# A change to a kernel

A Trainium2 kernel in raw Bass. Each change is traced through the code before it is run; then its result is given, and at the end why.

## The inputs

From the reference program:

~~~python
kernel_name = 'mk_decoder_postln_d2_seqx_r8_7eb2ee'
~~~

The reference program's inputs, by name, type and shape:

~~~text
x: float32 [8, 128, 256]
ctx_2048: float32 [8, 128, 256]
mask_Bx1xSxS_fk0: float32 [8, 1, 128, 128]
L0_attn_w_qkv: float32 [3072, 256]
L0_attn_w_out: float32 [256, 2048]
L0_attn_q_norm_w: float32 [64]
L0_attn_k_norm_w: float32 [64]
L0_xattn_Wq: float32 [256, 256]
L0_xattn_Wk: float32 [256, 256]
L0_xattn_Wv: float32 [256, 256]
L0_xattn_Wo: float32 [256, 256]
L0_xattn_gate: float32 [1, 32, 1, 1]
L0_ffn_gate_w: float32 [16, 256]
L0_ffn_w_gate: float32 [16, 176, 256]
L0_ffn_w_up: float32 [16, 176, 256]
L0_ffn_w_down: float32 [16, 256, 176]
L1_attn_W_qkv: float32 [768, 256]
L1_attn_b_qkv: float32 [768]
L1_attn_W_out: float32 [256, 256]
L1_attn_b_out: float32 [256]
L1_xattn_Wq: float32 [256, 256]
L1_xattn_bq: float32 [256]
L1_xattn_Wkv: float32 [256, 512]
L1_xattn_bkv: float32 [512]
L1_xattn_Wp: float32 [256, 256]
L1_xattn_bp: float32 [256]
L1_ffn_gate_w: float32 [256, 768]
L1_ffn_up_w: float32 [256, 768]
L1_ffn_down_w: float32 [768, 256]
L1_ffn_gate_scale: float32 [768]
L1_ffn_up_scale: float32 [768]
L1_ffn_down_scale: float32 [256]
~~~

## The kernel

This version passes the check below. Parts that the changes do not touch are left out, as marked.

~~~python
from contextlib import ExitStack
import numpy as np
import concourse.bass as bass
from concourse import mybir
F32 = mybir.dt.float32
BF16 = mybir.dt.bfloat16
FP8 = mybir.dt.float8e4
U32 = mybir.dt.uint32
I16 = mybir.dt.int16
FP16 = mybir.dt.float16
ALU = mybir.AluOpType
ACT = mybir.ActivationFunctionType
X = mybir.AxisListType.X
REDUCE_ABSMAX = bass.bass_isa.ReduceOp.absmax
P = 128
TILES = 8
D = 256
KD = D // P
H0, KV0, HD0 = 32, 8, 64
HX, HDX = 32, 8
H1, HD1 = 16, 16
E, F, TOPK = 16, 176, 6
EF = E * F
FB = EF // P
I1 = 768
IB = I1 // P
PAD = 32
STK = 64
GH = 4
ROUND = float(3 << 22)
LN_EPS, RMS_EPS = 1e-5, 1e-6
LN255 = float(np.log(255.0))
FP8_MAX = 240.0
HB = [3] * 6 + [4]
HB0 = [sum(HB[:j]) for j in range(len(HB))]
RING = 16 * P
# ... lines 37 to 43 stand in the diff
    def __init__(self, keys):
        self.at = {key: n for n, key in enumerate(keys)}
        self.count = len(keys)
        assert len(self.at) == self.count
    def done(self, tile, key):
        return self.at[key] + 1
MIXED = [("x", 0), ("a", 0), ("x", 1), ("a", 1), ("x", 2), ("a", 2), ("x", 3), ("a", 3), ("x", 4), ("x", 5), ("x", 6),
         ("x", 7)]
LAST = TILES - 1
def phase(b):
    return [(kind, b if kind == "x" else b + 1, 2 * i + j) for kind, i in MIXED
            if (b >= 0 if kind == "x" else b < LAST) for j in range(2)]
def set_steps(b):
    groups = phase(b)
    return {n: groups.index(("x", b, 4 * n + 3)) + 3 for n in range(4)} if b >= 0 else {}
O0_AT = {16: 0, 17: 1, 18: 2, 24: 3}
OUT0_AT = {s: range(2 * s - 40, 2 * s - 38) for s in range(20, 26)}
AFTER = {0: [("x1",)], 1: [("qkx",)], 2: [("vx",)], 3: [("k",), ("qk", 0), ("qk", 1)],
         4: [("qk", 2), ("qk", 3), ("h", 0)], 5: [("q0",), ("d", 0)], 6: [("q1",), ("h", 1)], 7: [("kT",), ("d", 1)],
         8: [("q2",), ("h", 2), ("qT", 0)], 9: [("d", 2)], 10: [("q3",), ("h", 3), ("qT", 1)], 11: [("d", 3)],
         12: [("v",), ("h", 4), ("qT", 2)], 13: [("d", 4)], 14: [("qT", 3)],
         15: [("h", 5), ("d", 5), ("c",), ("h", 6)]}
AFTER_DVE = {1: [("rx",)], 2: [("vx",)], 3: [("r", 0)], 4: [("s", 0), ("x", 0)], 5: [("r", 1)],
             6: [("s", 1), ("x", 1)], 7: [("r", 2)], 8: [("s", 2), ("x", 2)], 9: [("r", 3)],
             10: [("s", 3), ("x", 3)], 11: [("r", 4)], 12: [("s", 4), ("x", 4)], 13: [("v",)], 14: [("x", 5)]}
PROJ = ["k", "q0", "q1", "q2", "q3", "v"]
OWN, NEXT_BUT_ONE = ("h", "d"), ("k", "q0", "q1", "q2", "q3", "v", "kT", "qT", "r", "s")
def mixed(b):
    return b < LAST
def beside_expert(b, e, table):
    return [(what, *j) for what, *j in table.get(e, [])
            if what in OWN or (b + 2 if what in NEXT_BUT_ONE else b + 1) < TILES]
OPENING_TURNS = [("k0", 0, 0), ("k0", 0, 1), ("q0", 0, 0), ("ak", 0, 0), ("ak", 0, 1), ("q0", 0, 1), ("p", "a", 0, 0),
                 ("p", "a", 0, 1), ("q0", 0, 2), ("p", "a", 0, 2), ("p", "a", 0, 3), ("o0", 0, 0), ("q0", 0, 3),
# ... lines 78 to 80 left out
OPENING_PROJECTIONS = [("k", 0), ("q0", 0), ("v", 0), ("q1", 0), ("ck", 0), ("cv", 0), ("q2", 0), ("q3", 0), ("k", 1),
                       ("q0", 1), ("q1", 1), ("k2", 0), ("v2", 0), ("q2", 1), ("qkx", 0), ("q3", 1), ("vx", 0),
# ... lines 83 to 111 left out
def projections0():
    keys = list(OPENING_PROJECTIONS)
    for b in range(TILES):
# ... lines 115 to 119 left out
        for e in range(E):
            for what, *j in beside_expert(b, e, AFTER):
                if what in PROJ:
                    keys.append((what, m))
                elif what in ("qkx", "vx"):
# ... lines 125 to 148 left out
def transposes1():
    keys = []
    for i in range(STEPS_A):
        p, s, q, r = at_a(i)
        keys += [("x3", p), ("o1", q), ("qs", r)]
        keys += [("p", None if s is None else G1 * s + g) for g in (0, 1)] + [("x4", q), ("qk0", p)]
        keys += [("p", None if s is None else G1 * s + g) for g in (2, 3)] + [("qk1", p)]
# ... lines 156 to 168 left out
assert ROUND_FROM + len(PIECES) <= STEPS_A
def head0(g, i):
    return 8 * (g // 2) + g % 2 + 2 * i
def headx(g, i):
    return 4 * (4 * (g // 4) + i) + g % 4
def head1(g, i):
    return 4 * i + g
# ... lines 176 to 201 left out
class Lane:
    def __init__(self, sem, i, xinT, qk_pad, qkT, v_wide, att, attT, x4T, q2, stack, max2, x6):
        self.i = i
        self.xinT, self.qk_pad, self.qkT, self.v_wide = xinT, qk_pad, qkT, v_wide
        self.v = v_wide[:, 0:H1 * (HD1 + 1)].rearrange("p (h d) -> p h d", h=H1)
# ... lines 207 to 209 left out
def decoder(nc, a, mid, keys_dram, values_dram, out, debug=6):
    ctx = ExitStack()
    with ctx:
        def sb(name, shape, dt=F32):
            return ctx.enter_context(nc.sbuf_tensor(name, shape, dt))
# ... lines 215 to 218 left out
        w_qkv0 = sb("w_qkv0", [P, KD, (H0 + 2 * KV0) * HD0])
        w_out0 = sb("w_out0", [P, H0 * HD0 // P, D])
# ... lines 221 to 274 left out
        rope_q = sb("rope_q", [P, 2, HD0])
        rope_k = sb("rope_k", [P, 2, HD0])
        rope_x = sb("rope_x", [P, 2, 2, HDX])
        tanh_gate = sb("tanh_gate", [P, HX])
        neg_half = sb("neg_half", [P, 8])
        keys2T = sb("keys2T", [P, 2, HT, H1 // 2, P], BF16)
        over = Region(keys2T[:].rearrange("p o a b c -> p (o a b c)").bitcast(F32))
        w_kv2 = over.take(KD, 2 * D)
        b_kv2 = over.take(2 * D)
        key_stack = over.take(H1, STK, dt=BF16)
        key_stackT = over.take(8, P, dt=BF16)
        value_tile = over.take(D)
        kf, kq, r1, r2 = (over.take(D) for _ in range(4))
        key_scale = over.take(2, H1)
        vals2 = sb("vals2", [P, TILES, D], BF16)
        v_scale = sb("v_scale", [P, D])
        xin = sb("xin", [P, D])
        xinT = sb("xinT", [P, KD, P])
        ctxT = sb("ctxT", [P, KD, P])
        mask_in = sb("mask_in", [P, P])
        xa, xb, xc = (sb(n, [P, D]) for n in ("xa", "xb", "xc"))
        xaT, xbT = (sb(n, [P, KD, P]) for n in ("xaT", "xbT"))
        xT = {0: xinT, 1: xaT, 2: xbT}
        res = sb("res", [P, D])
        stats = sb("stats", [P, 6])
        mean_var = sb("mean_var", [P, 2])
        rstd = sb("rstd", [P, 1])
        carrier = sb("carrier", [P, 1])
        big = sb("big", [P, 2 * HX * PAD])
        bigT = sb("bigT", [P, FB, P])
        squares = sb("squares", [P, 2, 512])
        ropes = sb("ropes", [P, 3, 512])
        mean_sq = sb("mean_sq", [P, 2, 8])
        rms = sb("rms", [P, 2, 8])
# ... lines 309 to 317 stand in the diff
        recips = sb("recips", [P, 2, 32])
        recips0 = sb("recips0", [P, 2, GH])
        heads_words = w_out0[:].rearrange("p a b -> p (a b)")
        q0T = heads_words[:, 0:16 * P].rearrange("p (a b) -> p a b", a=16)
        k0T = heads_words[:, 16 * P:24 * P].rearrange("p (a b) -> p a b", a=8)
        first_q0T = opening_words[:, 0:16 * P].rearrange("p (a b) -> p a b", a=16)
        first_k0T = opening_words[:, 16 * P:24 * P].rearrange("p (a b) -> p a b", a=8)
        second_q = opening_words[:, 24 * P:40 * P]
# ... lines 326 to 332 stand in the diff
        router = sb("router", [P, 7, 20])
        oT = squares
        o_back = ropes[:, 0:2, :]
        vals2_words = vals2[:].rearrange("p a b -> p (a b)").bitcast(F32)
        th = vals2_words[:, 0:XB * F].rearrange("p (a b) -> p a b", a=XB)
        v_recip = vals2_words[:, XB * F:XB * F + D]
        hid = probs[:].rearrange("p a b -> p (a b)")
        hT = bigT[:, 16:22, :]
        stack = big[:, 1536:1536 + H1 * STK // 2].bitcast(BF16).rearrange("p (h d) -> p h d", h=H1)
        ps_s = ps("ps_s", [P, 2, 512])
        ps_o = ps("ps_o", [P, 2, 512])
        ps_t = ps("ps_t", [P, 2, 512])
        ps_p = ps("ps_p", [P, 2, 512])
        def score_bank(at):
            if at < KV0:
                return ps_s[:, at % 2, :]
            return (ps_p if at // 2 % 2 else ps_s)[:, at % 2, :]
        ps_e = [ps_s[:, 0, :], ps_s[:, 1, :], ps_o[:, 1, :]]
        ps_d = ps_o[:, 0, :]
        def sliding_bank(t, g):
            return ps_o[:, 1 if t else g % 2, :]
        def out0_bank(t):
            return ps_o[:, 1, 0:D] if t else ps_s[:, 0, 0:D]
        def q_place(t, j):
            return (second_q if t == 1 else big)[:, 512 * j:512 * (j + 1)]
        def turned_heads(t):
            return (q0T, k0T) if t else (first_q0T, first_k0T)
        def shared_scores(u):
            return (ps_s, ps_o, ps_t)[u % 3]
        def block_banks(b):
            return ps_s if b % 2 == 0 else ps_o
        def last_sums(d):
            return (ps_t if d < HT + 2 else block_banks(2 * IB - 2))[:, d % 2, 0:D]
# ... lines 366 to 374 left out
        ld_w = {n: sem(f"ld_{n}") for n in ("k0", "q0", "v0", "q123", "ctx0", "att0", "moe", "down0", "l1", "scales1", "ffn", "down1")}
# ... lines 376 to 405 left out
        gate_up = sem("gate_up")
        tanhed = sem("tanhed")
        hidden = sem("hidden")
        downed = sem("downed")
        mid_stored = sem("mid_stored")
        L0, L1 = Layer(sem, "0", T0, P0), Layer(sem, "1", T1, P1)
        N0 = Norms(sem, "0", res, stats, mean_var, rstd)
        taken1 = sem("taken1")
        q2_ready = sem("q2_ready")
        s2 = sem("s2")
        maxed2 = sem("maxed2")
        max2_ready = sem("max2_ready")
        exp2 = sem("exp2")
        round2 = sem("round2")
        out2 = sem("out2")
        turned2 = [sem(f"turned2_{i}") for i in range(TURNS)]
        heads_2 = sem("heads_2")
        ld_swapped = [sem(f"ld_swapped{t}") for t in range(TILES)]
        oq_turned = sem("oq_turned")
        oq_taken = sem("oq_taken")
        out2_done = sem("out2_done")
        x5_turned = sem("x5_turned")
        second5 = sem("second5")
        parts5 = sem("parts5")
        first5 = sem("first5")
        rest5 = sem("rest5")
        gate_up1 = sem("gate_up1")
        gated1 = sem("gated1")
        tanhed1 = sem("tanhed1")
        fused = sem("fused")
        ffirst = sem("ffirst")
        frest = sem("frest")
        fsecond = sem("fsecond")
# ... lines 439 to 445 stand in the diff
            return ap.bitcast(BF16).rearrange("p (h d) -> p h d", h=H1)
        def flat(ap):
            return ap.rearrange("p a b -> p (a b)")
        def region(t):
            return Region(t[:].rearrange("p a b -> p (a b)"))
        freed, outs, keys, dups = region(w_out0), region(w_outx), region(akT), Region(kdup[:].rearrange(
            "p a b c -> p (a b c)"))
        free = region(bigT)
        lanes = [
            Lane(sem, 0, xinT=xinT[:], qk_pad=pads(big[:, 0:2 * H1 * PAD]), qkT=bigT[:, 0:8, :],
                 v_wide=rest.take(nv1), att=att[:], attT=attT[:], x4T=xaT[:], q2=rest.take(D), stack=stack,
                 max2=rest.take(2, H1), x6=xc[:]),
            Lane(sem, 1, xinT=outs.take(KD, P), qk_pad=pads(v_all[:, 0:2 * H1 * PAD]),
                 qkT=bigT[:, 8:16, :], v_wide=rest.take(nv1), att=dups.take(D), attT=dups.take(KD, P),
                 x4T=outs.take(KD, P), q2=rest.take(D), stack=stack_of(keys.take(H1 * STK // 2)),
                 max2=rest.take(2, H1), x6=free.take(D))]
        ffn_down = flat(ropes[:])
        x5p = freed.take(3, KD, TILES * P, dt=BF16)
        homes = [Region(keys2T[:].rearrange("p o a b c -> p (o a b c)").bitcast(F32)), Region(turn_words),
                 Region(flat(w_qkv1))]
        fusep = [homes[b // 5].take(3, HALF, dt=BF16) for b in range(2 * IB)]
        tmp5 = free.take(LANES, D)
        first_words = w_qkv0[:].rearrange("p a b -> p (a b)").bitcast(BF16)
        swapped = [first_words[:, 8 * P * t:8 * P * (t + 1)] for t in range(5)]
        swapped += [free.take(8 * P, dt=BF16) for _ in range(5, TILES)]
        tts, gs, fuse, tmpf = squares, ropes[:, 0:2, :], probs[:, 0:2, :], probs[:, 2:4, :]
# ... lines 472 to 478 stand in the diff
        ld_mid = [sem(f"ld_mid{i}") for i in range(XINS)]
        def lane_of(t):
            return lanes[t % LANES]
        def group_tile(G):
            return G // G1, G % G1
        def tile_bank(n):
            return ps_p[:, L1.p.at["av", n] % 2, 0:D]
        def turned_tile(n):
            return tile_bank(n).rearrange("p (k n) -> p k n", k=KD)
        def tmp_tile(n):
            return tmp5[:, n % LANES, :].rearrange("p (k n) -> p k n", k=KD)
        def att2(t):
            return stackTs[:, t].bitcast(F32)[:, 0:D]
        block = ctx.enter_context(nc.Block())
        def heads(ap, n):
            return ap.rearrange("p (h d) -> p h d", h=n)
        def row(name, n):
            return a[name].rearrange("(o n) -> o n", o=1).broadcast_to([P, n])
        def two(name):
            return a[name].rearrange("(k p) n -> p k n", p=P)
        @block.sync
        def _(sp):
            sp.dma_start(ident[:], a["ident"]).then_inc(ld_ident, 16)
            nq = H0 * HD0
            sp.dma_start(w_qkv0[:, :, nq:nq + 512], two("wT_qkv0")[:, :, nq:nq + 512]).then_inc(ld_w["k0"], 16)
            sp.dma_start(xinT[:], a["xT"][0]).then_inc(ld_xT, 16)
            sp.wait_ge(ld_const, 16 * 7)
            for name, at, end in (("q0", 0, 512), ("v0", nq + 512, nq + 1024), ("q123", 512, nq)):
                sp.dma_start(w_qkv0[:, :, at:end], two("wT_qkv0")[:, :, at:end]).then_inc(ld_w[name], 16)
            sp.dma_start(ctxT[:], a["ctxT"][0]).then_inc(ld_ctx, 16)
            for t, src in ((w_x[:, :, D:2 * D], two("L0_xattn_Wk")), (w_x[:, :, 2 * D:3 * D], two("L0_xattn_Wv"))):
                sp.dma_start(t, src).then_inc(ld_w["ctx0"], 16)
            sp.dma_start(w_kv2, two("L1_xattn_Wkv")).then_inc(ld_kv2, 16)
# ... lines 512 to 524 left out
            for b in range(-1, TILES):
                n, m = b + 1, b + 2
                if n < TILES:
                    if b >= 0:
                        sp.wait_ge(L0.masked, n * GX)
                        sp.dma_start(mask_in[:], a["mask"][n]).then_inc(ld_mask, 16)
                        sp.wait_ge(L0.scores, G0.done(0, ("a", n, KV0 - 1)))
# ... lines 532 to 555 left out
                if b < 0:
                    sp.wait_ge(L0.scores, KV0)
# ... lines 558 to 593 left out
            sp.wait_ge(L1.scores, TILES * G1)
# ... lines 595 to 610 left out
            for t in range(TILES):
                sp.wait_ge(N6.x_ready, t + 1)
                sp.dma_start(out[t], lane_of(t).x6).then_inc(lane_of(t).stored, 16)
# ... lines 614 to 616 left out
        def _(pool):
            nc.gpsimd.memset(neg_half[:], -0.5).then_inc(pool_prep, 1)
            nc.gpsimd.memset(v_all[:], 1.0).then_inc(pool_prep, 1)
# ... lines 620 to 652 left out
            for u in range(TILES * H1):
                t, h = u // H1, u % H1
                q2s, max2 = q2ss[:, t], lane_of(t).max2
# ... lines 656 to 664 left out
        def _(act):
            act.dma_start(squares[:, 1, 0:HD0], row("L0_attn_k_norm_w", HD0)).then_inc(ld_const, 16)
            act.dma_start(rope_k[:], a["rope_k"]).then_inc(ld_const, 16)
            act.dma_start(squares[:, 0, 0:HD0], row("L0_attn_q_norm_w", HD0)).then_inc(ld_const, 16)
# ... lines 669 to 672 left out
            act.dma_start(tanh_gate[:], row("gate", HX)).then_inc(ld_gate, 16)
# ... lines 674 to 678 left out
            def sums_evac(b, n):
# ... lines 680 to 682 left out
                nc.scalar.activation(oT[:, n % 2, :], ps_o[:, 0, :], ACT.Copy).then_inc(oT_ready, 1)
# ... lines 684 to 829 left out
            def exps(s, pair):
                for G in (G1 * s + 2 * pair, G1 * s + 2 * pair + 1):
                    act.wait_ge(L1.shifted, G + 1)
                    nc.scalar.activation(probs[:, G % 4, :], probs[:, G % 4, :], ACT.Exp, scale=HD1 ** -0.5)\
                        .then_inc(L1.exped, 1)
            def probs_turned(s, pair):
                for G in (G1 * s + 2 * pair, G1 * s + 2 * pair + 1):
                    if G >= 2:
                        act.wait_ge(L1.summed, G - 1)
                    turned("p", G, probsT[:, G % 2, :])
            for i in range(STEPS_A):
                p, s, q, r = at_a(i)
                if p is not None:
                    turned("x3", p, lane_of(p).xinT, D)
                if q is not None:
                    turned("o1", q, lane_of(q).attT, D)
# ... lines 846 to 850 left out
                if q is not None:
                    turned("x4", q, lane_of(q).x4T, D)
                if s is not None:
                    exps(s, 1)
                if p is not None:
                    turned("qk0", p, lane_of(p).qkT[:, 0:4, :])
                if s is not None:
                    probs_turned(s, 1)
                if p is not None:
                    turned("qk1", p, lane_of(p).qkT[:, 4:8, :])
            def oq_take(n):
                act.wait_ge(oq_turned, n + 1)
                nc.scalar.activation(flat(lane_of(n).attT), tile_bank(n), ACT.Copy).then_inc(oq_taken, 1)
# ... lines 864 to 869 left out
            for u in range(TILES * H1):
# ... lines 871 to 875 left out
                nc.scalar.activation(n2[:, u % TURNS], flat(shared_scores(u)[:]),
                                     ACT.Exp, scale=q2s[:, 0, h:h + 1], bias=lane_of(t).max2[:, 1, h:h + 1],
# ... lines 878 to 927 left out
        def _(dve):
# ... lines 929 to 938 left out
            half = HD0 // 2
            for t, wrow in ((rope_q, squares[:, 0, 0:HD0]), (rope_k, squares[:, 1, 0:HD0])):
                step(nc.vector.tensor_tensor(t[:, 0, :], t[:, 0, :], wrow, ALU.mult))
                step(nc.vector.tensor_tensor(t[:, 1, 0:half], t[:, 1, 0:half], wrow[:, half:HD0], ALU.mult))
                step(nc.vector.tensor_tensor(t[:, 1, half:HD0], t[:, 1, half:HD0], wrow[:, 0:half], ALU.mult))
# ... lines 944 to 983 left out
            def group_step(groups, s):
                now, ahead = groups[s] if s < len(groups) else None, groups[s - 1] if s else None
                def scores_of(at):
                    return heads(score_bank(at), GH)
                if now:
                    at = G0.at[now]
                    p = heads(probs[:, at % 4, :], GH)
                    dve.wait_ge(L0.scores, at + 1)
                    if is_masked(now):
                        if at >= 4:
                            dve.wait_ge(L0.trans, T0.done(0, ("p", *GROUPS0[at - 4])))
                        nc.vector.tensor_tensor(p, scores_of(at), mask_in[:].unsqueeze(1).broadcast_to([P, GH, P]),
                                                ALU.add).then_inc(L0.masked, 1)
                if ahead:
                    last = G0.at[ahead]
                    q = heads(probs[:, last % 4, :], GH)
# ... lines 1000 to 1002 left out
                    nc.vector.tensor_tensor(q, q if is_masked(ahead) else scores_of(last),
                                            row_max[:, last % 4, :].unsqueeze(2).broadcast_to([P, GH, P]),
# ... lines 1005 to 1010 left out
            half = HD0 // 2
            def rotate(t, c):
# ... lines 1013 to 1022 left out
                nc.vector.tensor_tensor(t1, src, table[:, 0, :].unsqueeze(1).broadcast_to([P, 8, HD0]), ALU.mult)
                nc.vector.tensor_tensor(t2[:, :, 0:half], src[:, :, half:HD0],
                                        table[:, 1, 0:half].unsqueeze(1).broadcast_to([P, 8, half]), ALU.mult)
                link(nc.vector.tensor_tensor(t2[:, :, half:HD0], src[:, :, 0:half],
                                             table[:, 1, half:HD0].unsqueeze(1).broadcast_to([P, 8, half]),
# ... lines 1028 to 1032 left out
                nc.vector.tensor_scalar(mean_sq[:, (t * 5 + c) % 2, :], mean_sq[:, (t * 5 + c) % 2, :], 1.0 / HD0, RMS_EPS,
                                        ALU.mult, ALU.add).then_inc(msq, 1)
            def scale_heads(t, c):
# ... lines 1036 to 1039 left out
                r = rms[:, (t * 5 + c) % 2, :].unsqueeze(2).broadcast_to([P, 8, HD0])
# ... lines 1041 to 1050 left out
            def out0_norm(t, g):
                dve.wait_ge(L0.summed, G0.done(0, ("a", t, g)))
                o = heads(sliding_bank(t, g), GH)
                if g >= 2:
                    dve.wait_ge(out0_ready, t * KV0 + g - 1)
                r = recips0[:, g % 2, :]
                link(nc.vector.reciprocal(r, o[:, :, HD0]))
                nc.vector.tensor_tensor(heads(big[:, 512 * (g // 2):512 * (g // 2 + 1)], 8)[:, g % 2::2, :],
                                        o[:, :, 0:HD0], r.unsqueeze(2).broadcast_to([P, GH, HD0]), ALU.mult)\
                    .then_inc(out0_ready, 1)
            def sums_taken(b, n):
# ... lines 1062 to 1066 left out
                dst = dst[:, HDX * h0:HDX * (h0 + 16)].rearrange("p (i j d) -> p j i d", i=4, j=4)
                link(nc.vector.reciprocal(r, o[:, :, :, HDX]))
                if n >= 2:
                    link(nc.vector.tensor_tensor(r, r, gate, ALU.mult))
                nc.vector.tensor_tensor(dst, o[:, :, :, 0:HDX], r.unsqueeze(3).broadcast_to([P, 4, 4, HDX]),
# ... lines 1072 to 1086 left out
            def rotate_x(n):
                hh = HDX // 2
# ... lines 1089 to 1091 left out
                src = bank(L0, ("qkx", n)).rearrange("p (s h d) -> p s h d", s=2, h=HX)
                t1 = ropes[:, 0, :].rearrange("p (s h d) -> p s h d", s=2, h=HX)
                t2 = ropes[:, 1, :].rearrange("p (s h d) -> p s h d", s=2, h=HX)
                for s in range(2):
                    nc.vector.tensor_tensor(t1[:, s], src[:, s], rope_x[:, 0, s, :].unsqueeze(1)
                                            .broadcast_to([P, HX, HDX]), ALU.mult)
                    nc.vector.tensor_tensor(t2[:, s, :, 0:hh], src[:, s, :, hh:HDX], rope_x[:, 1, s, 0:hh].unsqueeze(1)
                                            .broadcast_to([P, HX, hh]), ALU.mult)
                    ins = nc.vector.tensor_tensor(t2[:, s, :, hh:HDX], src[:, s, :, 0:hh], rope_x[:, 1, s, hh:HDX]
                                                  .unsqueeze(1).broadcast_to([P, HX, hh]), ALU.mult)
                ins.then_inc(L0.proj_taken, 1)
                dve.wait_ge(L0.proj_taken, P0.done(0, ("qkx", n)))
                nc.vector.tensor_tensor(qk_pad[:, :, 0:HDX], heads(ropes[:, 0, :], 2 * HX),
                                        heads(ropes[:, 1, :], 2 * HX), ALU.add).then_inc(qkx_ready, 1)
# ... lines 1106 to 1133 left out
            def per_head(i):
                return key_scale[:, i, :].unsqueeze(2).broadcast_to([P, H1, HD1])
# ... lines 1136 to 1178 left out
            def beside_experts(b):
# ... lines 1180 to 1184 left out
                if following:
                    take(("ck", n), ak_pad[:, :, 0:HDX], HX)
                    take(("cv", n), avx[:, :, 0:HDX], HX)
# ... lines 1188 to 1201 left out
                for e in range(E):
# ... lines 1203 to 1213 left out
                    for what, *j in beside_expert(b, e, AFTER_DVE):
# ... lines 1215 to 1218 left out
                        elif what == "vx":
                            take(("vx", n), vx[:, :, 0:HDX], HX)
# ... lines 1221 to 1233 left out
            def take_v(t):
                take(("v", t), v0[:, :, 0:HD0], KV0)
# ... lines 1236 to 1238 left out
            def pair_shifted(pair):
                for g in (2 * pair, 2 * pair + 1):
                    dve.wait_ge(L0.scores, g + 1)
                    nc.vector.tensor_reduce(row_max[:, g % 4, :], heads(score_bank(g), GH), X, ALU.max)\
                        .then_inc(L0.maxed, 1)
                for g in (2 * pair, 2 * pair + 1):
# ... lines 1245 to 1247 left out
                    nc.vector.tensor_tensor(heads(probs[:, g % 4, :], GH), heads(score_bank(g), GH),
                                            row_max[:, g % 4, :].unsqueeze(2).broadcast_to([P, GH, P]),
# ... lines 1250 to 1253 left out
            def opening():
# ... lines 1255 to 1261 left out
                take(("ck", 0), ak_pad[:, :, 0:HDX], HX)
                take(("cv", 0), avx[:, :, 0:HDX], HX)
# ... lines 1264 to 1292 left out
                take(("vx", 0), vx[:, :, 0:HDX], HX)
# ... lines 1294 to 1341 left out
            def shift_pair(s, pair):
                for G in (G1 * s + 2 * pair, G1 * s + 2 * pair + 1):
                    psum, m = heads(ps_s[:, G % 2, :], GH), row_max[:, G % 4, :]
                    dve.wait_ge(L1.scores, G + 1)
                    nc.vector.tensor_reduce(m, psum, X, ALU.max).then_inc(L1.maxed, 1)
                    if G >= 4:
                        dve.wait_ge(L1.trans, L1.t.done(0, ("p", G - 4)))
                    dve.wait_ge(L1.maxed, G + 1)
                    nc.vector.tensor_tensor(heads(probs[:, G % 4, :], GH), psum,
                                            m.unsqueeze(2).broadcast_to([P, GH, P]), ALU.subtract)\
                        .then_inc(L1.shifted, 1)
            def take(q):
                lane = lane_of(q)
                o1 = ps_o[:, q % 2, 0:H1 * (HD1 + 1)].rearrange("p (a m d) -> p m a d", a=4, d=HD1 + 1)
                r1x = recips[:, q % 2, 0:H1].rearrange("p (m a) -> p m a", a=4)
                dve.wait_ge(L1.summed, G1 * q + G1)
                link1(nc.vector.reciprocal(r1x, o1[:, :, :, HD1]))
                nc.vector.tensor_tensor(lane.att.rearrange("p (m a d) -> p m a d", a=4, d=HD1), o1[:, :, :, 0:HD1],
                                        r1x.unsqueeze(3).broadcast_to([P, H1 // 4, 4, HD1]), ALU.mult)\
                    .then_inc(taken1, 1)
            def add_bias(p, i):
                lane, name = lane_of(p), ("q1", "k1", "v1")[i]
                dst = lane.v[:, :, 0:HD1] if i == 2 else lane.qk_pad[:, H1 * i:H1 * (i + 1), 0:HD1]
# ... lines 1365 to 1367 left out
            def queries(q):
                lane, q2s = lane_of(q), q2ss[:, q]
# ... lines 1370 to 1373 left out
                link1(nc.vector.tensor_scalar(q2, q2, HD1 ** -0.5, None, ALU.mult))
# ... lines 1375 to 1377 left out
                link1(nc.vector.tensor_tensor(heads(q2, H1), heads(q2, H1), q2s[:, 1, :].unsqueeze(2)
                                              .broadcast_to([P, H1, HD1]), ALU.mult))
# ... lines 1380 to 1385 left out
            for i in range(STEPS_A):
# ... lines 1387 to 1401 left out
                if p is not None:
                    if p < LANES:
                        link1(nc.vector.memset(lane_of(p).v_wide, 1.0))
# ... lines 1405 to 1417 left out
            def take_shared(t):
# ... lines 1419 to 1421 left out
                nc.vector.scalar_tensor_tensor(heads(att2(t), H1), heads(bank(L1, key, D), H1), float(1 << 24),
                                               r.unsqueeze(2).broadcast_to([P, H1, HD1]), ALU.mult, ALU.mult)\
# ... lines 1424 to 1444 left out
            for u in range(TILES * H1):
                t, h = u // H1, u % H1
                max2 = lane_of(t).max2
# ... lines 1448 to 1477 left out
            def out6(d):
                dve.wait_ge(lane_of(d).stored, 16 * (d // LANES) + 16)
                norm_out(N6, d, lane_of(d).x6)
# ... lines 1481 to 1523 left out
        def _(pe):
# ... lines 1525 to 1535 left out
            def transpose(L, key, src, nblocks, bf=False, fill=0, ready=None):
# ... lines 1537 to 1539 left out
                dense(ps_t[:, t % 2, :], fill)
# ... lines 1541 to 1548 left out
            def dense(bank, count):
                for _ in range(count):
                    nc.tensor.matmul(bank.rearrange("p (a b) -> p a b", a=4), ident_b[:],
                                     ident_b[:].unsqueeze(1).broadcast_to([P, 4, P]), start=True, stop=True)
            def pair_scores(first):
                kind, t, g = first
                at = G0.at[first]
                if at < KV0:
# ... lines 1557 to 1563 left out
                        pe.wait_ge(L0.shifted, at - 2)
                if kind == "a":
                    for j in range(2):
                        nc.tensor.matmul(heads(score_bank(at + j), GH), ident_b[:],
                                         mask_window[:].unsqueeze(1).broadcast_to([P, GH, P]), start=True, stop=False)
                for i in range(GH):
                    for j in range(2):
                        h = g + j
                        if kind == "a":
                            rows = slice(HD0 * (h % 2), HD0 * (h % 2) + HD0)
                            qT, kT = turned_heads(t)
                            q, k = qT[rows, head0(h, i) // 2, :], kT[rows, head0(h, i) // 4, :]
                        else:
                            rows = slice(PAD * (h % 4), PAD * (h % 4) + HDX)
                            place = headx(h % GX, i) // 4
                            q, k = qkT[rows, place, :], (qkT[:, 8:16, :] if h < GX else akT)[rows, place, :]
                        ins = nc.tensor.matmul(score_bank(at + j)[:, i * P:(i + 1) * P], q, k, start=kind == "x",
                                               stop=kind == "x" or i == GH - 1)
                        if i == GH - 1:
                            ins.then_inc(L0.scores, 1)
            def group_sum(L, b, g, dst, v):
                pe.wait_ge(L.trans_taken, L.t.done(0, ("p", g)))
                for i in range(GH):
                    ins = nc.tensor.matmul(dst(i), probsT[:, g % 2, i * P:(i + 1) * P], v(i), start=True, stop=True)
                ins.then_inc(L.summed, 1)
            def head_sums(group):
                kind, t, g = group
                at = G0.at[group]
                if kind == "a":
                    if t or g >= 2:
                        pe.wait_ge(out0_ready, t * KV0 + (g if t else g - 1))
                elif g % 4 == 0 and t * 4 + g // 4:
                    pe.wait_ge(oT_ready, t * 4 + g // 4)
                taken(L0, ("p", *group))
# ... lines 1598 to 1612 stand in the diff
            def padded(ap, first):
                return ap[:, first:first + 4, :].rearrange("p a b -> p (a b)")
            nq = H0 * HD0
            def project_in(t, key):
                col = {"k": nq, "v": nq + 512}.get(key)
                pe.wait_ge(ld_xT, t * 16 + 16)
                project(L0, (key, t), xT[0], w_qkv0, 512 * int(key[1]) if col is None else col, 512)
            def project_qkx(n):
                taken(L0, ("x1", n))
                project(L0, ("qkx", n), xT[1], w_x, 0, 2 * D)
            def ak_transposes(n):
                pe.wait_ge(L0.proj_taken, P0.done(0, ("ck", n)))
                for i in range(2):
                    transpose(L0, ("ak", n, i), lambda q: padded(ak_pad, 16 * i + 4 * q), 4)
            def qk_transposes(n, j):
                pe.wait_ge(qkx_ready, n + 1)
                transpose(L0, ("qk", n, j), lambda i: padded(qk_pad, 16 * j + 4 * i), 4)
            def c_transposes(n):
                pe.wait_ge(c_stack, n + 1)
                for half in range(2):
                    transpose(L0, ("c", n, half), lambda i: key_stack[:, 8 * half + 2 * i:8 * half + 2 * i + 2]
                              .rearrange("p a b -> p (a b)"), 4, bf=True)
            def k0_transposes(t):
                pe.wait_ge(normed, t * 5 + 1)
                for j in range(2):
                    transpose(L0, ("k0", t, j), lambda i: kdup[:, 4 * j + i].rearrange("p a b -> p (a b)"), 4)
            def q0_transposes(t, j):
                pe.wait_ge(normed, t * 5 + j + 2)
                transpose(L0, ("q0", t, j), lambda i: q_place(t, j)[:, i * P:(i + 1) * P], 4)
            def sums_back(b, n):
                transpose(L0, ("b", b, n), lambda j: oT[:, n % 2, j * P:(j + 1) * P], 4,
                          ready=(oT_ready, b * 4 + n + 1))
            def o0_turn(n, j):
                pe.wait_ge(out0_ready, n * KV0 + 2 * j + 2)
                transpose(L0, ("o0", n, j), lambda i: big[:, (4 * j + i) * P:(4 * j + i + 1) * P], 4)
            def out0(n, blocks):
                if blocks[0] == 0:
                    if n:
                        pe.wait_ge(out0_ready, n * KV0 + KV0)
                    else:
                        pe.wait_ge(L0.shifted, KV0)
# ... lines 1654 to 1669 left out
            def heads_phase(b):
# ... lines 1671 to 1674 left out
                for s in range(len(groups) + 3):
# ... lines 1676 to 1686 left out
                    if s < 2 and b in (0, LAST):
                        pe.wait_ge(L0.trans_taken, T0.at["p", *groups[0]])
                        dense(ps_t[:, 0, :], 3)
# ... lines 1690 to 1695 left out
                    if 2 <= s < len(groups) + 2:
                        group = groups[s - 2]
                        at = G0.at[group]
                        transpose(L0, ("p", *group), lambda i: probs[:, at % 4, i * P:(i + 1) * P], GH,
# ... lines 1700 to 1706 left out
            def beside_experts(b):
# ... lines 1708 to 1719 left out
                else:
                    dense(ps_s[:, 0, :], 5)
# ... lines 1722 to 1728 left out
                else:
                    dense(ps_s[:, 0, :], 8)
# ... lines 1731 to 1734 left out
                for e in range(E):
# ... lines 1736 to 1744 left out
                    for what, *j in beside_expert(b, e, AFTER):
# ... lines 1746 to 1752 left out
                            x_transpose(("x1", n), xa)
                        elif what == "qkx":
                            project_qkx(n)
                        elif what == "vx":
                            project(L0, ("vx", n), xT[1], w_x, 2 * D, D)
                        elif what == "qk":
                            qk_transposes(n, j[0])
                        elif what == "h":
                            pe.wait_ge(hidden, b * E + h_ready(j[0]) + 1)
                            transpose(L0, ("h", b, j[0]), lambda i: hid[:, (HB0[j[0]] + i) * P % RING:]
                                      [:, 0:P], HB[j[0]])
                        elif what == "d":
                            down_batch(b, j[0])
                        elif what == "c":
                            c_transposes(n)
            def pair_sums(pair):
                head_sums(("a", 0, 2 * pair))
                head_sums(("a", 0, 2 * pair + 1))
            def probs_transposes(g):
                transpose(L0, ("p", "a", 0, g), lambda i: probs[:, g % 4, i * P:(i + 1) * P], GH,
                          ready=(L0.exped, g + 1))
            def opening():
                pe.wait_ge(ld_w["k0"], 16)
                project_in(0, "k")
                pe.wait_ge(ld_w["q0"], 16)
                project_in(0, "q0")
                pe.wait_ge(ld_w["v0"], 16)
                project_in(0, "v")
                pe.wait_ge(ld_w["q123"], 16)
                project_in(0, "q1")
                k0_transposes(0)
                q0_transposes(0, 0)
                pe.wait_ge(ld_ctx, 16)
# ... lines 1786 to 1791 stand in the diff
                project_in(0, "q2")
                ak_transposes(0)
                project_in(0, "q3")
                q0_transposes(0, 1)
                probs_transposes(0)
                taken(L0, ("q0", 0, 1))
                pair_scores(("a", 0, 2))
                probs_transposes(1)
                pair_sums(0)
                project_in(1, "k")
                q0_transposes(0, 2)
                probs_transposes(2)
                taken(L0, ("q0", 0, 2))
                pair_scores(("a", 0, 4))
                probs_transposes(3)
                pair_sums(1)
                o0_turn(0, 0)
                project_in(1, "q0")
                q0_transposes(0, 3)
                probs_transposes(4)
                taken(L0, ("q0", 0, 3))
                pair_scores(("a", 0, 6))
                probs_transposes(5)
                pair_sums(2)
                o0_turn(0, 1)
                project_in(1, "q1")
                pe.wait_ge(ld_kv2, 16 * 2)
                project(L0, ("k2", 0), ctxT, w_kv2, 0, D)
                probs_transposes(6)
                probs_transposes(7)
                pair_sums(3)
                o0_turn(0, 2)
                out0(0, range(0, 12))
# ... lines 1825 to 1835 left out
                project(L0, ("vx", 0), xT[1], w_x, 2 * D, D)
                for j in range(4):
                    qk_transposes(0, j)
                project_in(1, "v")
                q0_transposes(1, 2)
                c_transposes(0)
                q0_transposes(1, 3)
            opening()
            for b in range(TILES):
                heads_phase(b)
                beside_experts(b)
            down_batch(LAST, len(HB) - 1)
            pe.wait_ge(hidden, E * TILES)
            pe.wait_ge(L0.trans_taken, T0.count)
            pe.wait_ge(ld_w["l1"], 16 * 9)
            def turn(key, n, src, nblocks, bf=False):
                transpose(L1, (key, n), src, nblocks, bf=bf)
            def turned(key, n):
                pe.wait_ge(L1.trans_taken, L1.t.done(0, (key, n)))
            def causal_scores(s, pair):
                lane, G = lane_of(s), G1 * s + 2 * pair
                if G:
                    pe.wait_ge(L1.shifted, G)
                for j in range(2):
                    nc.tensor.matmul(heads(ps_s[:, j, :], GH), ident_b[:],
                                     mask_causal[:].unsqueeze(1).broadcast_to([P, GH, P]), start=True, stop=False)
                for n in range(GH):
                    for j in range(2):
                        g = 2 * pair + j
                        rows, at = slice(PAD * g, PAD * g + HD1), head1(g, n) // 4
                        ins = nc.tensor.matmul(ps_s[:, j, n * P:(n + 1) * P], lane.qkT[rows, at, :],
                                               lane.qkT[rows, 4 + at, :], start=False, stop=n == GH - 1)
                        if n == GH - 1:
                            ins.then_inc(L1.scores, 1)
            def causal_turns(s, pair):
                for G in (G1 * s + 2 * pair, G1 * s + 2 * pair + 1):
# ... lines 1872 to 1881 stand in the diff
                    turned("qk1", s)
                    causal_scores(s, 0)
                if p is not None:
                    pe.wait_ge(ld_mid[p % XINS], 16 * (p // XINS) + 16)
                    turn("x3", p, lambda k: xins[p % XINS][:, k * P:(k + 1) * P], KD)
                if q is not None:
                    pe.wait_ge(taken1, q + 1)
                    turn("o1", q, lambda k: lane_of(q).att[:, k * P:(k + 1) * P], KD)
                if r is not None:
                    pe.wait_ge(q2_ready, r + 1)
                    turn("qs", r, lambda n: lane_of(r).stack[:, 2 * n:2 * n + 2, :].rearrange("p a b -> p (a b)"), 8,
                         bf=True)
                if p is not None:
                    turned("x3", p)
                    project(L1, ("q1", p), lane_of(p).xinT, w_qkv1, 0, D)
                if q is not None:
                    turned("o1", q)
                    project(L1, ("out1", q), lane_of(q).attT, w_out1, 0, D)
                if s is not None:
                    causal_turns(s, 0)
                if p is not None:
                    project(L1, ("k1", p), lane_of(p).xinT, w_qkv1, D, D)
                if s is not None:
                    causal_scores(s, 1)
                    if s == 0:
                        pe.wait_ge(L0.proj_taken, P0.done(0, ("down", LAST)))
                    if s >= 2:
                        pe.wait_ge(taken1, s - 1)
                    pe.wait_ge(L1.proj_taken, L1.p.done(0, ("v1", s)))
                    causal_sums(s, 0)
                if p is not None:
                    project(L1, ("v1", p), lane_of(p).xinT, w_qkv1, 2 * D, D)
                if q is not None:
                    pe.wait_ge(N4.x_ready, q + 1)
                    turn("x4", q, lambda k: x4s[:, q, k * P:(k + 1) * P], KD)
                if p is not None:
                    pe.wait_ge(L1.proj_taken, L1.p.done(0, ("q1", p)))
                    turn("qk0", p, lambda n: padded(lane_of(p).qk_pad, 4 * n), 4)
                if s is not None:
                    causal_turns(s, 1)
                if q is not None:
                    turned("x4", q)
                    project(L1, ("q2", q), lane_of(q).x4T, w_q2, 0, D)
                if p is not None:
                    pe.wait_ge(L1.proj_taken, L1.p.done(0, ("k1", p)))
                    turn("qk1", p, lambda n: padded(lane_of(p).qk_pad, 16 + 4 * n), 4)
# ... lines 1928 to 1931 left out
            pe.wait_ge(L1.shifted, TILES * G1)
# ... lines 1933 to 1939 left out
            def out_project(n):
                pe.wait_ge(oq_taken, n + 1)
                for k in range(KD):
                    ins = nc.tensor.matmul(tile_bank(n), lane_of(n).attT[:, k, :], w_p2[:, k, :], start=(k == 0),
# ... lines 1944 to 1965 left out
            for u in range(HEADS + SUM_LAG):
                if u < HEADS:
# ... lines 1968 to 1977 left out
                    for n in range(2):
                        r = slice(STK * n, STK * n + 3 * HD1)
# ... lines 1980 to 1982 left out
                if u >= SUM_LAG:
# ... lines 1984 to 1991 left out
                    for n in range(TILES):
                        ins = nc.tensor.matmul(ps_p[:, av % 2, h * HD1:(h + 1) * HD1],
                                               n2T[:, v % TURNS, n * P:(n + 1) * P].bitcast(FP16),
                                               vals2[:, n, h * HD1:(h + 1) * HD1].bitcast(FP16), start=(n == 0),
# ... lines 1996 to 2044 left out
def constants():
# ... lines 2046 to 2056 left out
    c["rope_k"] = tables(HD0)
    c["rope_q"] = (tables(HD0) * np.float32(HD0 ** -0.5)).astype(np.float32)
    x = tables(HDX)
    c["rope_x"] = np.stack([x * np.float32(HDX ** -0.5), x], 2).astype(np.float32)
    return c
def lay_out(inputs):
# ... lines 2063 to 2070 left out
    arrays["gate"] = np.ascontiguousarray(g["L0_xattn_gate"].reshape(HX))
# ... lines 2072 to 2099 left out
~~~

## The check

Each version is built for the chip and then run in the instruction-level simulator with its race detector on. The run must end, and the outputs must be finite and agree with the reference within bounds. A version can fail by a data race, a semaphore race, a deadlock, NaN or inf, wrong values, a read of memory that it has not written, or a refusal by the build. The simulator fills memory that was never written with NaN and refuses most reads of bytes that still belong to an earlier tile.

## Change 1, to the kernel above

~~~diff
--- before.py
+++ after.py
@@ -37,7 +37,6 @@
 XB = 3
 FBS = [2, 2, 1, 1]
 FB0 = [sum(FBS[:j]) for j in range(len(FBS))]
-WIDE = 128
 GX = HX // GH
 G1 = H1 // GH
 class Order:
@@ -309,9 +308,8 @@
         kdup = sb("kdup", [P, KV0, 2, HD0])
         akT = sb("akT", [P, KV0, P])
         nv0, nvx = KV0 * (HD0 + 1), HX * (HDX + 1)
-        v_all = sb("v_all", [P, nv0 + 2 * nvx + WIDE])
-        v0_wide, vx_wide, avx_wide = v_all[:, 0:], v_all[:, nv0:], v_all[:, nv0 + nvx:]
-        v0 = v0_wide[:, 0:KV0 * (HD0 + 1)].rearrange("p (h d) -> p h d", h=KV0)
+        v_all = sb("v_all", [P, nv0 + 2 * nvx])
+        v0 = v_all[:, 0:KV0 * (HD0 + 1)].rearrange("p (h d) -> p h d", h=KV0)
         probs = sb("probs", [P, 4, 512])
         probsT = sb("probsT", [P, 2, 512])
         row_max = sb("row_max", [P, 4, GH])
@@ -326,7 +324,7 @@
         qk_pad = big[:, 0:2 * HX * PAD].rearrange("p (h d) -> p h d", d=PAD)
         qkT = bigT[:, 0:16, :]
         ak_pad = kdup[:].rearrange("p a b c -> p (a b c)").rearrange("p (h d) -> p h d", d=PAD)
-        vx, avx = (w[:, 0:HX * (HDX + 1)].rearrange("p (h d) -> p h d", h=HX) for w in (vx_wide, avx_wide))
+        vx, avx = (v_all[:, nv0 + i * nvx:nv0 + (i + 1) * nvx].rearrange("p (h d) -> p h d", h=HX) for i in range(2))
         o0T = [bigT[:, 8:12, :], bigT[:, 12:16, :], bigT[:, 16:20, :], bigT[:, 0:4, :]]
         att = sb("att", [P, D])
         attT = sb("attT", [P, KD, P])
@@ -439,7 +437,7 @@
         fparts = sem("fparts")
         last_down = sem("last_down")
         scaled_scales = sem("scaled_scales")
-        nv1 = H1 * (HD1 + 1) + WIDE - HD1 - 1
+        nv1 = H1 * (HD1 + 1)
         def pads(ap):
             return ap.rearrange("p (h d) -> p h d", d=PAD)
         def stack_of(ap):
@@ -472,7 +470,6 @@
         N4, N5, N6 = (Norms(sem, f"_{n}", *zip(*((r, rest.take(6), rest.take(2), rest.take(1)) for r in pair)))
                       for n, pair in ((4, (res[:], dups.take(D))), (5, (xa[:], dups.take(D))),
                                       (6, (free.take(D), free.take(D)))))
-        assert nv1 >= (H1 - 1) * (HD1 + 1) + WIDE
         for used in (rest, freed, outs, keys, dups, free, *homes):
             assert used.at <= used.ap.shape[-1]
         xins = [xin[:], flat(ctxT[:]), xin2]
@@ -1598,15 +1595,13 @@
                 for i in range(GH):
                     turned_probs = probsT[:, at % 2, i * P:(i + 1) * P]
                     if kind == "a":
-                        ins = nc.tensor.matmul(sliding_bank(t, g)[:, i * WIDE:(i + 1) * WIDE], turned_probs,
-                                               wide(v0_wide, head0(g, i) // 4, HD0 + 1), start=True, stop=True)
+                        ins = nc.tensor.matmul(sliding_bank(t, g)[:, i * P:i * P + HD0 + 1], turned_probs,
+                                               v0[:, head0(g, i) // 4, :], start=True, stop=True)
                     else:
                         ins = nc.tensor.matmul(ps_o[PAD * i:PAD * i + HDX + 1, 0, g % 4 * P:(g % 4 + 1) * P],
                                                (vx if g < GX else avx)[:, headx(g % GX, i), :], turned_probs,
                                                start=True, stop=True)
                 ins.then_inc(L0.summed, 1)
-            def wide(ap, n, w):
-                return ap[:, n * w:n * w + WIDE]
             def x_transpose(key, x):
                 transpose(L0, key, lambda k: x[:, k * P:(k + 1) * P], KD,
                           ready=(N0.x_ready, NORMS0.done(0, key)))
@@ -1786,6 +1781,7 @@
                 pe.wait_ge(ld_w["ctx0"], 16 * 2)
                 project(L0, ("ck", 0), ctxT, w_x, D, D)
                 pe.wait_ge(dve_done, 1)
+                dense(ps_o[:, 0, :], 1)
                 taken(L0, ("q0", 0, 0))
                 pair_scores(("a", 0, 0))
                 project(L0, ("cv", 0), ctxT, w_x, 2 * D, D)
@@ -1872,10 +1868,10 @@
                     pe.wait_ge(L1.exped, G + 1)
                     turn("p", G, lambda n: probs[:, G % 4, n * P:(n + 1) * P], GH)
             def causal_sums(s, pair):
-                w = HD1 + 1
+                sums = ps_o[:, s % 2, 0:H1 * (HD1 + 1)].rearrange("p (h d) -> p h d", h=H1)
                 for G in (G1 * s + 2 * pair, G1 * s + 2 * pair + 1):
-                    group_sum(L1, 0, G, lambda n: wide(ps_o[:, s % 2, :], GH * (G % G1) + n, w),
-                              lambda n: wide(lane_of(s).v_wide, head1(G % G1, n), w))
+                    group_sum(L1, 0, G, lambda n: sums[:, GH * (G % G1) + n, :],
+                              lambda n: lane_of(s).v[:, head1(G % G1, n), :])
             for i in range(STEPS_A):
                 p, s, q, r = at_a(i)
                 if s is not None:
~~~

### Trace

1. The diff, in order:
 - `WIDE = 128` is removed.
 - `v_all` loses 128 columns. `v0` is cut directly from `v_all`, and the `*_wide` names go.
 - `vx, avx` are cut directly from `v_all` at `nv0` and `nv0 + nvx`.
 - `nv1` shrinks, which affects `rest.take(nv1)` for both lanes.
 - The assert on `nv1` goes.
 - In `head_sums` kind "a", the output in `sliding_bank` narrows from 128 to 65 columns, and the moving operand becomes `v0[:, n, :]`. `wide` is removed.
 - `opening` gains `dense(ps_o[:, 0, :], 1)` on the PE queue.
 - `causal_sums` writes 17 columns per head instead of 128 and reads 17 columns of `lane.v`.

2. Offsets in `v_all`. `nv0 = 8*65 = 520` and `nvx = 32*9 = 288`, so the new width is 520+576 = 1096. `vx` for i=0 covers 520:808, and `avx` for i=1 covers 808:1096. The old slices began at 520 and 808 with 288 columns each, so the places are identical and the last ends exactly at the tensor's end. Lane 1 takes `v_all[:, 0:2 * H1 * PAD]` = 0:1024, which lies inside 1096. `memset(v_all[:], 1.0)` still covers every column, so the ones column of each head is written. Nothing runs out of bounds.

3. Layer 1 buffers. The old `nv1` was 16*17+128-17 = 383; the new one is 272. `self.v = v_wide[:, 0:H1 * (HD1 + 1)]` needs exactly 272. `nc.vector.memset(lane_of(p).v_wide, 1.0)` covers all 272 columns for the first trip of each lane, and `add_bias` writes `lane.v[:, :, 0:HD1]`, leaving column 16 at one. The later `rest.take` regions move down by 111 words for each lane's take; they are fp32 words, so 4-byte alignment holds, and the `used.at` check gets looser. The removed assert protected only the wide reads.

4. Operands of kind "a". For g=0, i=0: `head0` = 0, so v head 0, output columns 0:65. For g=3, i=2: `head0` = 8+1+4 = 13, 13//4 = 3, so `v0[:, 3, :]` is columns 195:260, output 256:321. For g=7, i=3: `head0` = 24+1+6 = 31, v head 7, columns 455:520, output 384:449. The old `wide(v0_wide, n, 65)` began at 65n, so the first 65 columns hold the same products. Input [P,65] and output [P,65] agree, and one output stays in one 2 KiB bank. Operand starts are multiples of 4 bytes, as the Trainium skill's SBUF page asks under operand start alignment.

5. Who reads the columns no longer written? `out0_norm` takes `o[:, :, HD0]` and `o[:, :, 0:HD0]`, columns 0..64 of each 128-column block. All are written, so this reader is covered.

6. The other reader is `nc.scalar.activation(oT[:, n % 2, :], ps_o[:, 0, :], ACT.Copy)`, which reads all 128 partitions and 512 columns. The kind "x" matmuls write only `PAD * i : PAD * i + HDX + 1`, which is partitions 0:9, 32:41, 64:73 and 96:105. Partitions 9:32 and their like must come from an earlier write. Before the change, the "a" sums for t=0 with even g filled 4*128 = 512 columns. Now they fill only 0:65, 128:193, 256:321 and 384:449, so columns such as 65:128 in partition 20 would stay unwritten and give NaN. Does the added line close this?

7. `dense(ps_o[:, 0, :], 1)` issues one matmul with output `bank.rearrange("p (a b) -> p a b", a=4)`, shape [128,4,128], and moving `ident_b[:].unsqueeze(1).broadcast_to([P, 4, P])`. It writes 128 partitions and 512 columns of bank 0 with 0 and 1, all finite. It stands before `pair_sums(0)`, hence before the first head sum and before any heads phase. The leftover rows stay finite from then on: "a" outputs, "x" outputs and `ps_d` results only replace them. After the transpose, a leftover partition becomes a leftover column of its own, and `sums_taken` takes `0:HDX` and `HDX` per head. The gap closes.

8. Is `ident_b` ready at the dense matmul? The neighbour above is `pe.wait_ge(dve_done, 1)`. Below come `taken(L0, ("q0", 0, 0))` and then `pair_scores(("a", 0, 0))`, whose mask matmul also reads `ident_b`. The writer of `ident_b` is in left-out lines. The printed wait that stands ahead of its earliest visible use also stands ahead of the new line. The only printed wait skipped is for the evacuation of transposed q, which has no visible part in making `ident_b`. A small doubt remains.

9. Can the dense write meet another engine on `ps_o` bank 0? Projections go through `bank(L0, ...)`, whose body is left out; layer 1's `tile_bank` shows `ps_p`. Transposes go to `ps_t`. `score_bank` for at<8 is `ps_s`, and `out0_bank(0)` is `ps_s`. No printed reader of `ps_o` precedes `L0.summed` reaching 1. The first "a" sum at g=0 follows dense on the same queue. The tensor engine page says matmuls start and complete in program order, so `ins.then_inc(L0.summed, 1)` on a later matmul also covers the dense write for DVE and ACT. No wait or increment was removed, so every semaphore count stands.

10. Bank 1 of `ps_o` also lost columns: "a" groups with odd g at t=0, and all groups for t>0. Its printed readers are `out0_norm` (65 per block), `out0_bank(1+)` columns 0:D after its own matmuls, `ps_e[2]` after expert matmuls, and layer 1. No printed whole-bank copy like that of bank 0 reads it before a full write.

11. Layer 1 sums. `sums` is `ps_o[:, s % 2, 0:272]` as 16 blocks of 17. For G%4 = 0, n=0 the output is 0:17. For G%4 = 2, n=1, index 9, it is 153:170. For G%4 = 3, n=3, index 15, it is 255:272. Old starts were 17*index, identical, with each tail overwritten by the next head. `head1(3, 3)` = 15, so `lane.v[:, 15, :]` is 255:272 of 272. `take` reads exactly 0:272 with `a` over G%4 and `m` over n. Each matmul is a single `start=True, stop=True` group, so the bit clearing of the bank that the PSUM page describes hurts no open sum.

12. Leftover names: `wide(` is gone from both printed callers, and `v_wide` in `Lane` is a different name that remains. The generator for `vx, avx` reads `v_all`, `nv0` and `nvx`, all defined earlier.

13. Forecast: no printed fault. The riskiest new situation is the full-bank ACT read of `ps_o[:, 0, :]` over columns the narrow sums leave alone. The dense matmul in `opening` covers every byte, ahead of the first sum and ordered by `L0.summed`. The residue of doubt is the left-out writer of `ident_b` and the body of `bank`.

Verdict before the run: it passes the check (chance of passing: 88 in 100).

### Result

The version passed the check. It also gave the right result on a Trainium2 chip.

## Why change 1 passed

A near version read memory that it had not written, or went out of bounds:

~~~text
RuntimeError: Attempt to read data for psum tensor ps_o (id: 2) accessed memory that's partially uninitialized
~~~

From that version to this one:

~~~diff
--- before.py
+++ after.py
@@ -1782,4 +1782,5 @@
                 project(L0, ("ck", 0), ctxT, w_x, D, D)
                 pe.wait_ge(dve_done, 1)
+                dense(ps_o[:, 0, :], 1)
                 taken(L0, ("q0", 0, 0))
                 pair_scores(("a", 0, 0))
~~~

The weakest place is PSUM bank 0 of `ps_o`. For kind "x", a matmul writes `ps_o[PAD * i:PAD * i + HDX + 1, 0, ...]`, so the four values of `i` fill only partitions 0:9, 32:41, 64:73 and 96:105. `nc.scalar.activation(oT[:, n % 2, :], ps_o[:, 0, :], ACT.Copy)` then reads all 128 partitions and 512 columns.

In the old kernel the opening "a" sums with even `g` wrote 4 × 128 = 512 columns on all partitions and so covered the other rows. The new sums write 65 of each 128 columns, 260 in all.

The added `dense(ps_o[:, 0, :], 1)` writes the whole bank on the same PE queue before `pair_sums(0)`. The unused rows become columns after `sums_back`, and the printed part of `sums_taken` uses only `0:HDX` and column `HDX` of each head.

The near version differs by that one line and was refused with "partially uninitialized" on `ps_o`. The message names no instruction; the reader is likely this copy. The deciding rule, that every PSUM byte read must have been written, comes from the check and the message.

The trace in hindsight. The forecast was right. Step 6 found the gap and step 7 decided the case by showing that `dense` covers 128 partitions and 512 columns before the first sum.

Step 6 is false in "would stay unwritten and give NaN": the near version's run ended in a refusal of the read of `ps_o`, with no NaN reported.

Steps 8 and 9 rested on left-out lines, the writer of `ident_b` and the body of `bank`; the clean run settles both for the simulator, and the chip gave the right result. Step 10 also leaned on left-out score matmuls. The offsets in steps 2, 3, 4 and 11 recount correctly.

To carry over. When a change narrows matmul outputs in a PSUM bank, look for a later reader of the whole bank that relied on the old width for rows or columns its own producers never write, and check that another write covers them first.
